# A change to a kernel

A Trainium2 kernel in Tile. Each change is traced through the code before it is run; then its result is given, and at the end why.

## The inputs

The reference program's inputs, by name, type and shape:

~~~text
x: float32 [32, 512, 32, 32]
L0_conv_w1: float32 [1024, 512]
L0_conv_w2: float32 [512, 1024]
L1_conv_kernels: float32 [512, 16, 3, 3]
L2_conv_in_w: float32 [512, 512]
L2_conv_in_b: float32 [512]
L2_conv_c1_w: float32 [256, 256]
L2_conv_c1_b: float32 [256]
L2_conv_c2_w: float32 [256, 256, 2, 2]
L2_conv_c2_b: float32 [256]
L2_conv_c3_w: float32 [256, 256, 2, 2]
L2_conv_c3_b: float32 [256]
L2_conv_out_w: float32 [512, 256]
L2_conv_out_b: float32 [512]
L2_conv_xw1: float32 [40, 256]
L2_conv_dtw1: float32 [256, 8]
L2_conv_dtb1: float32 [256]
L2_conv_Al1: float32 [256, 16]
L2_conv_Dv1: float32 [256]
L2_conv_g1: float32 [256]
L2_conv_be1: float32 [256]
L2_conv_xw2: float32 [40, 256]
L2_conv_dtw2: float32 [256, 8]
L2_conv_dtb2: float32 [256]
L2_conv_Al2: float32 [256, 16]
L2_conv_Dv2: float32 [256]
L2_conv_g2: float32 [256]
L2_conv_be2: float32 [256]
L2_conv_xw3: float32 [40, 256]
L2_conv_dtw3: float32 [256, 8]
L2_conv_dtb3: float32 [256]
L2_conv_Al3: float32 [256, 16]
L2_conv_Dv3: float32 [256]
L2_conv_g3: float32 [256]
L2_conv_be3: float32 [256]
L3_conv_w_offset: float32 [3, 1, 3]
L3_conv_w_deform: float32 [3]
L3_conv_b_deform: float32 []
~~~

## The kernel

This version passes the check below. Parts that the changes do not touch are left out, as marked.

~~~python
from contextlib import ExitStack
import concourse.bass as bass
import concourse.tile as tile
from concourse import mybir
from concourse._compat import with_exitstack
from concourse.masks import make_identity
F32 = mybir.dt.float32
BF16 = mybir.dt.bfloat16
AF = mybir.ActivationFunctionType
ALU = mybir.AluOpType
P = 128
CT = 4
HW = 1024
# ... lines 14 to 21 left out
HB = 512
# ... lines 23 to 27 left out
FRONT = (30.9, 63.6)
INPUTS = (109.0, 112.0)
Z = (86.2, 90.1)
DOWN = 114.3
LOWER = (11.8, 36.0)
FINE1 = (21.1, 47.3)
FINE0 = (55.2, 78.2)
OUTPUT = (112.5, 123.5)
BACK = (65.7, 148.5)
SPECTRA = (51.7, 128.4)
# ... lines 38 to 40 left out
FRONT_E = (45.0, 45.0)
INPUTS_E = 8.0
LOWER_E = (0.0, 24.0)
EVACUATE = 85.0
LN_LATE = 10.1
B_AHEAD, A_AHEAD, L_AHEAD, DB_AHEAD = 5.8, 5.9, 14.7, 1.3
# ... lines 47 to 53 stand in the diff
        self.kept = 0
        self.subs = {}
class Op:
    def __init__(self, seq, key, eng, dur, fn, size):
        self.seq, self.key, self.eng, self.dur, self.fn, self.size = seq, key, eng, dur, fn, size
        self.waits, self.users, self.acq, self.bufs = 0, [], [], []
        self.part = 0
        self.start = self.end = None
class Plan:
# ... lines 63 to 71 left out
    def op(self, eng, dur, fn, r=(), w=(), key=0.0, acq=(), size=0):
# ... lines 73 to 75 left out
        if eng == "PE":
            dur *= PE_RATE
        o = Op(len(self.ops), key, eng, dur, fn, size)
        o.cross = self.cross
        before, touched = {}, {}
# ... lines 81 to 110 left out
    def order(self):
# ... lines 112 to 120 left out
        ready = {e: [] for e in engines}
# ... lines 122 to 141 left out
        while events:
            now = events[0][0]
            touched = set()
            while events and events[0][0] <= now:
# ... lines 146 to 149 left out
                elif kind == 1:
                    touched.add(o)
# ... lines 152 to 164 left out
            while again:
                again = False
                for e in engines:
                    while idle[e] <= now and ready[e]:
                        _, _, o = heapq.heappop(ready[e])
# ... lines 170 to 203 left out
def between(order):
    pe = [o for o in order if o.eng == "PE"]
    ends = {}
    for i, o in enumerate(pe):
        for b in o.bufs:
            if b.kept:
                ends.setdefault((b, o.part), [i, i])[1] = i
    opens = {v[0]: k for k, v in ends.items()}
    spare, line = {}, []
    for i, (o, after) in enumerate(zip(pe[:-1], pe[1:])):
        if i in opens:
            line.append(opens[i])
        line = [b for b in line if ends[b][1] > i]
        gap = after.start - o.start - o.dur
        if line and gap > KEEP_MIN:
            b, part = max(line, key=lambda k: k[0].kept)
            lo = part * b.kept
# ... lines 221 to 235 stand in the diff
def kernel_body(ctx: ExitStack, tc: tile.TileContext, t: dict, out: bass.AP):
    nc = tc.nc
    x = t["x"]
    B = x.shape[0]
    const = ctx.enter_context(tc.tile_pool(name="const", bufs=1))
# ... lines 241 to 245 left out
    shapes = {
# ... lines 247 to 257 left out
        "xd": ([P, HB], F32, 1, False),
        "g2": ([P, 2, HB], F32, 4, False),
        "sx": ([P, 2, HW], F32, 1, False),
# ... lines 261 to 263 left out
        "dg": ([P, P], F32, 1, True),
        "sv": ([P, 16, 2], F32, 2, True),
        "dt": ([P, 2, HW], F32, 4, True),
        "cb": ([P, HW], F32, 2, True),
        "da": ([P, HW], F32, 2, True),
        "yv": ([P, HW], F32, 2, True),
        "yc": ([P, 256], F32, 1, True),
        "ln": ([P, 2, HB], F32, 1, True),
# ... lines 272 to 279 left out
    banks = {"mm": ([P, HB], 2, False), "pb": ([P, HW], 2, True), "y0": ([P, HB], 1, True), "y1b": ([P, HB], 1, True)}
    scratch = {
        "xr": ([P, CT, HW], 5), "xo": ([P, CT, HW], 3), "zs": ([2, P, HW], 4), "fs": ([2, P, HW], 4),
# ... lines 283 to 306 left out
    for w in tiles["sv"]:
# ... lines 308 to 356 left out
    sel_b = const.tile([96, 4, P], BF16, name="sel_b")
    none_b = const.tile([96, P], BF16, name="none_b")
    nc.vector.memset(none_b, 0.0)
    def bcast_load(name, n):
        w = const.tile([P, n], F32, name=f"w_{name}")
        later(w, t[name].to_broadcast([P, n]))
# ... lines 363 to 373 left out
    halves = [slice(h * HB, (h + 1) * HB) for h in range(2)]
    def flat(ap):
        names = " ".join("abcd"[: len(ap.shape) - 1])
        return ap.rearrange(f"p {names} -> p ({names})")
    def mm():
        return pl.buf("mm")
    def pe(fn, dur, r, w, key, acq=()):
        return pl.op("PE", dur, fn, r, w, key, acq)
    def act(fn, n, r, w, key, ptr=False, acq=()):
        return pl.op("ACT", t_act(n, ptr), fn, r, w, key, acq)
    def dve(fn, n, r, w, key, acq=()):
        return pl.op("DVE", t_dve(n), fn, r, w, key, acq)
    def pool(fn, n, r, w, key, acq=()):
        return pl.op("POOL", t_pool(n), fn, r, w, key, acq)
    def dma(fn, size, r, w, key, acq=()):
# ... lines 389 to 391 left out
    def bn(sm, o, src, key, read):
        for h in range(2):
            dve(
                lambda h=h: nc.vector.bn_stats(
                    sm.t[:, o + 6 * h : o + 6 * h + 6], src()[:, halves[h]]
                ),
                HB, read, [(sm, (o, h))], key,
# ... lines 399 to 405 stand in the diff
            lambda: nc.gpsimd.tensor_tensor(dst(), v(), mhalf[:, 0:n], ALU.pow), 240, bufs, bufs, key
        )
    def group_stats(mean, var, gm, rstd, q, w, key, read, write, n=CT):
        ps = mm()
# ... lines 410 to 414 left out
        act(lambda: nc.scalar.copy(gm(), ps.t[:, 0:n]), n, [ps], write, key)
        act(lambda: nc.scalar.activation(q(), q(), AF.Square), n, write, write, key)
        p2 = mm()
        def sums():
            nc.tensor.matmul(p2.t[:, 0:n], lhsT=gavg, rhs=q(), start=True, stop=False)
            nc.tensor.matmul(p2.t[:, 0:n], lhsT=gavg, rhs=var(), start=False, stop=True)
        pe(sums, 0.59, [*read, *write], [p2], key)
        dve(lambda: nc.vector.tensor_scalar_add(w(), p2.t[:, 0:n], 1e-5), n, [p2], write, key)
        root(rstd, w, n, write, key)
    def sigmoid_to(dst, v, e, n, read, write, key, bias=0.0):
        act(
            lambda: nc.scalar.activation(e(), v(), AF.Exp, scale=-1.0, bias=bias), n, read, write, key
        )
        act(lambda: nc.scalar.activation(e(), e(), AF.Copy, bias=1.0), n, write, write, key)
        dve(lambda: nc.vector.reciprocal(dst(), e()), n, write, write, key)
# ... lines 430 to 436 stand in the diff
        cw, ix, sf, w, in2 = pl.buf("cb"), pl.buf("cb"), pl.buf("xd"), pl.buf("wt"), pl.buf(None)
        dma(lambda: nc.sync.dma_start(cw.t[:, 0:512], flat(t["c1_w"])), P * 2048, [], [cw], key)
        dma(lambda: nc.sync.dma_start(ix.t, flat(t["in_wx"])), P * 4096, [], [ix], key)
        def in_all():
# ... lines 441 to 445 left out
        for i in range(0, len(late), 4):
            def go(part=late[i : i + 4]):
                for f in part:
                    f()
            pl.op("SP", 4 * T_DMA, go, [], [(ready, i)], key, size=P * 1024)
        dma(lambda: nc.sync.dma_start(sf.t[0:96], flat(t["sel_b"])), P * 2048, [], [sf], key)
        dve(lambda: nc.vector.tensor_copy(flat(sel_b), sf.t[0:96]), HB, [sf], [(ready, "b")], key)
        for k in range(CT):
            ps = mm()
            def product(ps=ps, k=k):
                for j in range(2):
                    nc.tensor.matmul(
                        ps.t[:, 0:256], lhsT=ix.t[:, j * HB + k * P : j * HB + (k + 1) * P],
# ... lines 459 to 463 left out
        ps = mm()
# ... lines 465 to 471 left out
        late_ = [(ready, i) for i in range(0, len(late), 4)]
        pe(biases, 0.6, [cw, *late_], [ps], key)
        dve(lambda: nc.vector.tensor_add(c_b[0], c_b[0], ps.t[:, 0:2]), 2, [ps, *late_], [(ready, "c")], key)
        for i, al in enumerate(A):
            act(lambda al=al: nc.scalar.activation(al, al, AF.Exp), 32, late_, [(ready, ("A", i))], key)
            act(lambda al=al: nc.scalar.mul(al, al, -1.0), 32, [(ready, ("A", i))], [(ready, ("A", i))], key)
        act(lambda: nc.scalar.mul(nb_def, nb_def, -1.0), 1, late_, [(ready, "d")], key)
        for i in range(3):
            for k in range(3):
                def tap(i=i, k=k):
                    o = band[:, i, 2 - k : 2 - k + P]
                    nc.vector.scalar_tensor_tensor(
                        o, in0=ident, scalar=w_off[:, 3 * i + k : 3 * i + k + 1], in1=o,
                        op0=ALU.mult, op1=ALU.add,
                    )
                dve(tap, P, [*late_, (ready, ("w", i))], [(ready, ("w", i))], key)
        for i in (1, 2):
            terms = (BE[1], BE[1], BE[0], BE[1]) if i == 1 else (BE[2], BE[2])
            pool(
                lambda i=i, z=terms: nc.gpsimd.tensor_add(besum[i], z[0], z[1]), 2, late_,
                [(ready, ("e", i))], key,
            )
            for z in terms[2:]:
                pool(
                    lambda i=i, z=z: nc.gpsimd.tensor_add(besum[i], besum[i], z), 2,
                    [(ready, ("e", i))], [(ready, ("e", i))], key,
                )
        return in2
    def spectra(b, k0, k1):
        for c in range(CT):
            key = k0 + (k1 - k0) * c / CT
            sx, sm = pl.buf("sx" if b else "dt"), pl.buf("sms")
            st = (stats[b][0], (b, c))
# ... lines 505 to 508 left out
            a, z = (sx, 0), [(sx, (1, h)) for h in range(2)]
            dma(
                lambda b=b, c=c, sx=sx: nc.sync.dma_start(sx.t[:, 0, :], xv[b, :, c, :]),
                P * HW * 4, [], [a], key,
            )
            dma(
                lambda b=b, c=c, sx=sx: nc.sync.dma_start(sx.t[:, 1, :], t["xt"][b, c]),
                P * HW * 4, [], z, key,
            )
            bn(sm, 0, lambda sx=sx: sx.t[:, 0, :], key, [a])
            gs = (sm, "g")
            group_stats(
                cols(12), cols(13), s(0), s(1), cols(14), cols(15), key, [(sm, (0, 2))], [gs, st], 1,
            )
            act(
                lambda b=b, c=c, sm=sm: nc.scalar.copy(stat(b)[:, 3:5, c], sm.t[:, 12:14]), 2,
                [(sm, (0, 2))], [st], key,
            )
            dve(
# ... lines 528 to 534 stand in the diff
                    ps = mm()
                    def turn(ps=ps, h=h, sx=sx):
                        for j in range(4):
                            i = (h * 4 + j) * P
                            nc.tensor.transpose(
                                ps.t[:, j * P : (j + 1) * P], sx.t[:, 0, i : i + P], ident
                            )
                    pe(turn, 0.8, [a], [ps], key)
                    act(
                        lambda ps=ps, h=h, sx=sx: nc.scalar.copy(sx.t[:, 1, halves[h]], ps.t), HB,
                        [ps], [z[h]], key,
                    )
                for h in range(2):
                    ps = mm()
                    def dcts(ps=ps, h=h, sx=sx):
                        for j in range(4):
                            i = (h * 4 + j) * P
                            nc.tensor.matmul(
                                ps.t[:, j * P : (j + 1) * P], lhsT=sx.t[:, 1, i : i + P], rhs=dct,
                                start=True, stop=True,
                            )
                    pe(dcts, 1.15, [z[h], st if step else (sm, (0, 2))], [ps], key)
                    if step == 0:
                        def put(ps=ps, h=h, sx=sx):
                            dst = sx.t[:, 0, :].rearrange("p (k r) -> p r k", k=IMG)
                            nc.scalar.copy(
                                dst[:, h * 16 : (h + 1) * 16, :],
                                ps.t.rearrange("p (r k) -> p r k", k=IMG),
                            )
                        act(put, 1000, [ps], [a], key, True)
                    else:
                        act(
                            lambda ps=ps, h=h, sx=sx, sm=sm, s=s: nc.scalar.activation(
# ... lines 568 to 580 stand in the diff
                        lambda sx=sx, sm=sm: nc.scalar.activation(
                            sx.t[:, 0, 0:IMG], sx.t[:, 0, 0:IMG], AF.Identity, bias=sm.t[:, 16:17]
                        ),
                        IMG, [gs, a], [a], key, True,
                    )
            g2 = (sm, "s")
            pool(
                lambda sm=sm: nc.gpsimd.tensor_add(sm.t[:, 24:26], sm.t[:, 20:22], sm.t[:, 22:24]), 2,
                [g2], [g2], key,
            )
            def tiny(o, i, by, f, op0, sm=sm, key=key, g2=g2):
                dve(
# ... lines 593 to 599 stand in the diff
            dve(
                lambda sm=sm: nc.vector.tensor_scalar_add(sm.t[:, 34:35], sm.t[:, 34:35], 1e-6), 1,
                [g2], [g2], key,
            )
            root(cols(35), cols(34), 1, [g2], key)
            tiny(36, 24, 35, -1.0 / HW, ALU.mult)
            act(
                lambda sm=sm, sx=sx: nc.scalar.activation(
# ... lines 608 to 614 stand in the diff
                    stat(b)[:, 2, c : c + 1], sm.t[:, 37:38], 1.0 / HW
                ),
                1, [g2], [st], key,
            )
    def weights(b, first="dt"):
        w = pl.buf("wt" if b else first)
        return w, lambda: w.t if b else w.t.rearrange("p a l -> p (a l)")
    def channel_weights(b0, n, key):
        sm = pl.buf("smw")
        sg = stats[b0][0]
        st = [(sg, (b, c)) for b in range(b0, b0 + n) for c in range(CT)]
        def hid(k):
            return sm.t[:, k * n : (k + 1) * n]
        for h in range(2):
            w, wf = weights(b0, "f1")
            dma(
                lambda wf=wf, h=h: nc.sync.dma_start(
                    wf().rearrange("p (c m) -> p c m", c=CT), t["w1"][:, :, h * HB : (h + 1) * HB]
# ... lines 633 to 636 left out
            for m in range(4):
                def up(wf=wf, ps=ps, m=m):
                    for c in range(CT):
                        nc.tensor.matmul(
                            ps.t[:, m * n : (m + 1) * n],
                            lhsT=wf()[:, c * HB + m * P : c * HB + (m + 1) * P],
                            rhs=sg.t[:, 0:n, 2, c], start=(c == 0), stop=(c == CT - 1),
                        )
                pe(up, 1.28, [w, *st], [ps], key)
# ... lines 646 to 651 left out
        for h in range(2):
            w, wf = weights(b0, ("y1", "sx")[h])
# ... lines 654 to 671 left out
            sigmoid_to(
# ... lines 673 to 675 left out
                [(sm, "e"), *st], key,
# ... lines 677 to 688 left out
    def front(b, S, k0, k1):
        xb = pl.buf("x")
        sm = pl.buf("smf")
        st = [(stats[b][0], (b, c)) for c in range(CT)]
# ... lines 693 to 712 left out
        sk, ps = pl.buf("smk"), mm()
        def blocks(ps=ps):
# ... lines 715 to 722 left out
        act(lambda ps=ps: nc.scalar.copy(sk.t[:, 0:48], ps.t[0:96, 0:48]), 48, [ps], [(sk, 0)], k0)
# ... lines 724 to 736 left out
        xr = S["xr"] = pl.buf("xr")
        sn = pl.buf("smn")
        for c in range(CT):
            key = k0 + (k1 - k0) * (c + 0.3) / (CT + 1)
# ... lines 741 to 750 left out
            act(
                lambda ps=ps, wk=wk: nc.scalar.copy(
# ... lines 753 to 756 left out
            pool(
                lambda wk=wk, c=c: g.tensor_mul(
                    wk.t[0:96], wk.t[0:96], by_block(0)[:, :, c : c + 1].to_broadcast([96, 4, 96])
# ... lines 760 to 764 left out
            pool(
                lambda c=c, centre=centre: g.tensor_mul(
                    centre(),
                    ident[32:64, 32:64].rearrange("p (o m) -> p o m", o=1).to_broadcast([32, 4, 32]),
                    by_block(2)[32:64, :, c : c + 1].to_broadcast([32, 4, 32]),
# ... lines 770 to 778 left out
            for h in range(2):
# ... lines 780 to 788 left out
                for n, dy in enumerate((1, 0, 2)):
# ... lines 790 to 800 left out
                                start=(n == 0), stop=(n == 2),
                            )
                    pe(conv, 1.12, [wk, pk], [ps], key, [xb])
                act(
                    lambda c=c, h=h, ps=ps: nc.scalar.activation(
# ... lines 806 to 819 stand in the diff
        def n_(i):
            return lambda: sn.t[:, 4 * i : 4 * i + 4]
        moments(n_, mean1, f(0), sn, key, [sm], st)
        gm, rstd, o2, q2, w2 = (n_(i) for i in range(4, 9))
        group_stats(f(0), n_(2), gm, rstd, q2, w2, key, [sn, *st], [sn])
        pool(lambda: g.tensor_mul(o2(), gm(), rstd()), 4, [sn], [sn], key)
        act(lambda: nc.scalar.activation(o2(), o2(), AF.Copy, scale=-1.0), 4, [sn], [sn], key)
        for c in range(CT):
            def xc(c=c):
                return xb.t[:, c, :]
            affine(xc, xc, col(rstd, c), col(o2, c), [sn, (xb, c)], [(xb, c)], key)
        S["hn"] = xb
    def dense(w, rhs, m, cols, reads, ps, key, acq=(), opened=False):
# ... lines 833 to 839 left out
    def down_conv(lv, f, side, S, key):
        n = side * side
        w, wf = weights(S["b"])
        dma(lambda: nc.sync.dma_start(wf(), flat(t[f"c{lv}_w"])), P * 8192, [], [w], key)
        fo = pl.buf(f"f{lv}")
        for m in range(2):
            ps = mm()
            for k in range(2):
                for q0 in (0, 2):
                    def part(m=m, k=k, q0=q0, ps=ps):
# ... lines 850 to 858 left out
                    pe(part, 2 * max(0.93 * t_mm(n), 0.285), [w, f], [ps], key, [fo])
            act(
                lambda m=m, ps=ps: nc.scalar.activation(
                    fo.t[:, m, :], ps.t[:, 0:n], AF.Identity, bias=c_b[lv - 1][:, m : m + 1]
# ... lines 863 to 865 left out
        S[lv] = fo
    def scan_inputs(S, k0, k1, kz, kd):
        def at(i):
            return k0 + (k1 - k0) * i
        xb = S["hn"]
        hn = [lambda c=c: xb.t[:, c, :] for c in range(CT)]
        xc = [(xb, c) for c in range(CT)]
        w = pl.buf("wt")
        dma(lambda: nc.sync.dma_start(w.t, in2_d), P * 8192, [in2, ready], [w], at(0) - 5)
        def in_w(k):
            return w.t[:, k * HB : (k + 1) * HB]
        zd = S["zs"] = pl.buf("zs")
        f1 = S[1] = pl.buf("f1")
        for m in range(2):
            for h, cols in enumerate(halves):
                ps = mm()
                dense(in_w, hn, m, cols, ([w], xc), ps, at(0.25 * (2 * m + h)), [f1])
                act(
# ... lines 884 to 886 left out
                    HB, [ps], [(f1, (m, h))], at(0.25 * (2 * m + h)), True,
                )
        fs = S["fs"] = pl.buf("fs")
# ... lines 890 to 894 left out
        gs = [pl.buf("g2") for _ in range(2)]
# ... lines 896 to 906 left out
        key = kz[1]
# ... lines 908 to 919 left out
    def prepare(lv, f, n, pre, k0, k1, gs, acq=()):
# ... lines 921 to 924 left out
        for h, s0 in enumerate(range(0, n, w)):
# ... lines 926 to 961 left out
            if n == HW:
                gs, parts = [pl.buf("g2") for _ in range(2)], []
# ... lines 964 to 984 left out
    def halfs(g, w):
        k = 1 if w == HB else 2
        return flat(g.t)[:, 0 : 2 * k * w].rearrange("p (i a l) -> p i a l", i=k, a=2)
# ... lines 988 to 994 left out
    def softplus(parts, key):
        once = dict.fromkeys((g, w) for g, _, _, w, *_ in parts)
        looked_up(
            "softplus",
            [
                (
# ... lines 1001 to 1003 left out
                    max(2 * w, HB) if w < HB else w,
# ... lines 1005 to 1027 left out
    def layer_norm(lv, yv, ybufs, to, tobufs, n, key):
        ln, ps = pl.buf("ln"), mm()
        def mean(ps, of, bufs):
            for d in range(2):
                pe(
# ... lines 1033 to 1035 left out
                    t_mm(n), bufs, [ps], key, [ln, *(b[0] for b in tobufs)],
# ... lines 1037 to 1039 left out
        mean(ps, yv, ybufs)
        for d in range(2):
            dve(lambda d=d: nc.vector.tensor_sub(yv(d), yv(d), ps.t[:, 0:n]), n, [ps, ybufs[d]], [ybufs[d]], key)
            act(lambda d=d: nc.scalar.activation(sq(d), yv(d), AF.Square), n, [ybufs[d]], [(ln, d)], key)
        p2 = mm()
        mean(p2, sq, [(ln, 0), (ln, 1)])
        act(
            lambda: nc.scalar.activation(sq(0), p2.t[:, 0:n], AF.Ln, bias=eps5), n, [p2], [(ln, 0)], key,
            True,
        )
        act(lambda: nc.scalar.activation(p2.t[:, 0:n], sq(0), AF.Exp, scale=-0.5), n, [(ln, 0)], [p2], key)
        for d in range(2):
            dve(
                lambda d=d: nc.vector.scalar_tensor_tensor(
# ... lines 1054 to 1060 stand in the diff
            for h in range(2):
                for a in range(2):
                    def go(d=d, h=h, a=a):
                        o = y1.t[:, d, halves[h]].rearrange("p (r a k b) -> p r a k b", a=2, k=16, b=2)
                        i = y2.t[:, d, :].rearrange("p (r k o) -> p r k o", k=16, o=1)
                        nc.gpsimd.tensor_add(
                            o[:, :, a], o[:, :, a],
                            i[:, 8 * h : 8 * h + 8].to_broadcast([P, 8, 16, 2]),
                        )
                    pool(go, 256, [(y1, (d, h)), (y2, d)], [(y1, (d, h))], key)
    def summed(ps, n, parts, below, side, reads, key, acq=()):
# ... lines 1072 to 1082 left out
        def go():
            o = ps.t[:, 0:n].rearrange("p (r a k b) -> p r a k b", a=2, k=k, b=2)
            i = below().rearrange("p (r k o) -> p r k o", k=k, o=1).to_broadcast([P, k, k, 2])
# ... lines 1086 to 1088 left out
    def scan(h, da, db, rev):
        v = [z[:, ::-1] if rev else z for z in (h, da, db)]
        nc.vector.tensor_tensor_scan(v[0], v[1], v[2], 0.0, ALU.mult, ALU.add)
    def skip_weights(lv, d, key):
        dg = pl.buf("dg")
        act(
            lambda: nc.scalar.activation(dg.t, ident, AF.Copy, scale=Dv[lv][:, d : d + 1]), P, [ready],
            [dg], key, True,
        )
        return dg
    class Clock:
        def __init__(self, b, u):
# ... lines 1101 to 1106 stand in the diff
        if rev:
            raised(S["y1"], S["y2"], ck.key())
        pl.cross = pl.CROSS
# ... lines 1110 to 1117 stand in the diff
                z = pl.buf("dt")
                dt.append(z)
                spread(
                    lambda z=z: z.t, lambda i, ch=ch: dd.t[:, ch, :].rearrange("a c l -> c a l"),
                    P * HW * 8, [(dd, (d, h)) for h in range(2)], [z], ck.key(L_AHEAD - q),
                )
            for n, k in enumerate(range(NS // NQ) if d == 0 else reversed(range(NS // NQ))):
                cb = cbs[k] if d and n < 2 else pl.buf("cb")
                if cb is not cbs.get(k):
                    cbs[k] = cb
                    spread(
                        lambda cb=cb: cb.t,
                        lambda i, k=k: cd.t[k * NQ + i : k * NQ + i + 1].to_broadcast([32, HW]),
# ... lines 1131 to 1133 left out
                for q in range(4):
                    g = d * 4 + q
                    pb, da, h = pl.buf("pb"), pl.buf("da"), pl.buf("h")
                    def bcast(pb=pb, k=k):
                        for cols in halves:
                            nc.tensor.matmul(
                                pb.t[:, cols], lhsT=sel_b[:, k, :], rhs=sb.t[:, cols],
# ... lines 1141 to 1143 left out
                    act(
                        lambda da=da, z=dt[q], k=k, g=g: nc.scalar.activation(
                            da.t, z.t[:, 1, :], AF.Exp, scale=A[lv][:, k, g : g + 1]
                        ),
                        HW, [dt[q]], [da], ck.key(A_AHEAD), True,
# ... lines 1149 to 1153 left out
                    pl.op(
                        "DVE", 2.21, lambda h=h, da=da, pb=pb: scan(h.t, da.t, pb.t, rev), [da, pb], [h],
# ... lines 1156 to 1160 left out
                    )
                    hs.append(h)
                    ck.u += 1
                for i, cols in enumerate(halves):
                    def add(i=i, cols=cols, hs=hs, acc=acc, n=n):
# ... lines 1166 to 1172 stand in the diff
            yv.append(y)
            dma(
                lambda y=y, d=d: nc.sync.dma_start(y.t, f.t[d]), P * HW * 4, [(f, d)],
                [(y, 0), (y, 1)], ck.key(8),
            )
            dg = skip_weights(lv, d, ck.key(8))
            for i, cols in enumerate(halves):
                pe(
                    lambda i=i, cols=cols, acc=acc, y=y, dg=dg: nc.tensor.matmul(
                        acc[i].t, lhsT=dg.t, rhs=y.t[:, cols], start=False, stop=True
                    ),
                    t_mm(HB), [dg, (y, i)], [acc[i]], ck.key(2),
                )
                act(
                    lambda i=i, cols=cols, acc=acc, y=y: nc.scalar.copy(y.t[:, cols], acc[i].t), HB,
                    [acc[i]], [(y, i)], ck.key(3),
                )
        pl.cross = pl.BESIDE
        if not rev:
            S["y1"] = pl.buf("y1")
        y1 = S["y1"]
        for i, cols in enumerate(halves):
# ... lines 1195 to 1200 left out
            layer_norm(
                lv, yc, yb, yc if rev else yo, yb if rev else ob, HB, ck.key() + (0.0 if rev else LN_LATE)
# ... lines 1203 to 1205 left out
            g = pl.buf("g2")
            for d in range(2):
                dma(
                    lambda d=d, g=g, cols=cols: nc.sync.dma_start(g.t[:, d, :], S["zs"].t[d, :, cols]),
                    P * 2048, [(S["zs"], (d, i)), yb[d]], [(g, d)], ck.key(),
                )
                pool(
                    lambda d=d, yo=yo, yc=yc: nc.gpsimd.tensor_add(yo(d), yo(d), yc(d)), HB,
                    [yb[d], ob[d]], [ob[d]], ck.key(),
                )
                pool(
                    lambda d=d, yo=yo, g=g: nc.gpsimd.tensor_mul(yo(d), yo(d), g.t[:, d, :]), HB,
                    [ob[d], (g, d)], [ob[d]], ck.key(),
                )
    def both(lv, f, pre, ysum, below, n, ck):
        sb, cd, dd = pre.pop(f"{lv}_{n}")
        pl.cross = pl.CROSS
        nk = HW // (4 * n)
        cb = pl.buf("cb")
        def cbv():
            return cb.t[:, 0 : 4 * n].rearrange("p (k l) -> p k l", k=4)
        spread(
            cbv,
            lambda i: cd.t.rearrange("(k i) l -> i k l", i=NQ)[i : i + 1].to_broadcast([32, 4, n]),
# ... lines 1230 to 1237 stand in the diff
            return z.rearrange("p (k q l) -> p k q l", k=nk, q=4)
        o = [P, nk, 4, n]
        for d in range(2):
            dt = pl.buf("dt")
            def quads(a, dt=dt):
# ... lines 1243 to 1249 left out
            for k0 in range(0, 4, nk):
                pb = pl.buf("pb")
                def bcast(pb=pb, k0=k0):
                    for h in range(2):
                        if nk == 1:
                            src = sb.t.rearrange("p (o l) -> p o l", o=1).to_broadcast([96, 2, n])
                            nc.tensor.matmul(
                                pb.t[:, halves[h]].rearrange("p (o l) -> p o l", o=2),
                                lhsT=sel_b[:, k0, :], rhs=src, start=True, stop=True,
                            )
                            continue
                        for k in range(h * nk // 2, (h + 1) * nk // 2):
                            src = sb.t.rearrange("p (o l) -> p o l", o=1).to_broadcast([96, 4, n])
                            nc.tensor.matmul(
                                pieces(pb.t)[:, k, :, :], lhsT=sel_b[:, k0 + k, :], rhs=src,
                                start=True, stop=True,
                            )
                pe(bcast, 0.55 if nk == 1 else 0.58, [sb], [pb], ck.key(CB_AHEAD))
                dve(
                    lambda pb=pb, quads=quads: nc.vector.tensor_mul(
                        pieces(pb.t),
                        quads(0).rearrange("p (o q) l -> p o q l", o=1).to_broadcast(o),
# ... lines 1272 to 1275 left out
                if nk > 1:
                    pr = pl.buf("da")
                    pool(
                        lambda pr=pr, quads=quads, k0=k0, d=d: nc.gpsimd.tensor_mul(
                            pieces(pr.t),
                            quads(1).rearrange("p (o q) l -> p o q l", o=1).to_broadcast(o),
                            A[lv][:, k0 : k0 + nk, d * 4 : d * 4 + 4]
                            .rearrange("p k (q o) -> p k q o", o=1).to_broadcast(o),
# ... lines 1284 to 1286 left out
                da, sv = pl.buf("da"), pl.buf("sv")
                def ends(da=da):
                    return pieces(da.t).rearrange("p k q l -> p (k q) l")
                if nk > 1:
                    act(
                        lambda da=da, pr=pr: nc.scalar.activation(da.t, pr.t, AF.Exp), HW, [pr], [(da, 0)],
                        ck.key(6),
                    )
                else:
                    for q in range(4):
                        g = d * 4 + q
                        act(
                            lambda da=da, quads=quads, q=q, g=g, k0=k0: nc.scalar.activation(
                                pieces(da.t)[:, 0, q, :], quads(1)[:, q, :], AF.Exp,
                                scale=A[lv][:, k0, g : g + 1],
# ... lines 1302 to 1318 stand in the diff
                    pl.op(
                        "DVE", 2.21, lambda h=h, da=da, pb=pb, r=r: scan(h.t, da.t, pb.t, r == 1),
                        [da, pb], [h], ck.key(),
                    )
                    pool(
                        lambda h=h, k0=k0: nc.gpsimd.tensor_mul(
                            pieces(h.t), pieces(h.t),
                            cbv()[:, k0 : k0 + nk, :].rearrange("p k (o l) -> p k o l", o=1).to_broadcast(o),
                        ),
                        HW, [h, cb], [h], ck.key(),
                    )
                    def add(h=h, r=r, k0=k0, d=d):
                        for k in range(nk):
                            for q in range(4):
# ... lines 1333 to 1350 stand in the diff
        for r in range(2):
            act(
                lambda r=r: nc.scalar.copy(yvv()[:, :, r, :], accv(r)[:, :, 0:n]), 2 * n, [acc[r]],
                [(y, 0), (y, 1)], ck.key(E_AHEAD),
            )
# ... lines 1356 to 1359 left out
        layer_norm(lv, yd, yb, yd, yb, 2 * n, ck.key())
        for d in range(2):
# ... lines 1362 to 1367 left out
            act(
                lambda d=d, ps=ps: nc.scalar.activation(
                    ysum.t[:, d, :], ps.t[:, 0:n], AF.Identity, bias=besum[lv][:, d : d + 1]
# ... lines 1371 to 1373 left out
    def coarse(S, pre, ck):
        y3, y2 = pl.buf("y3"), pl.buf("y2")
        both(2, S[3], pre, y3, None, 64, ck)
        both(1, S[2], pre, y2, y3, 256, ck)
        S["y2"] = y2
    def output(S, k0, k1):
        y1 = S["y1"]
        sm = S["smb"] = pl.buf("smb")
        xo = S["xo"] = pl.buf("xo")
        st = [(stats[S["b"]][0], (S["b"], c)) for c in range(CT)]
        def v(i):
            return lambda: sm.t[:, 4 * i : 4 * i + 4]
        near = lambda: stat(S["b"])[:, 0, :]
        act(
            lambda: nc.scalar.activation(v(4)(), near(), AF.Copy, scale=-1.0), 4, st, [(sm, "b")], k0
        )
        for m in range(CT):
            key = k0 + (k1 - k0) * m / CT
            xt, g = pl.buf("t4" if S["b"] < B - 1 else "h"), pl.buf("g2")
            dma(
                lambda m=m, xt=xt: nc.sync.dma_start(xt.t, S["xr"].t[:, m, :]), P * HW * 4,
                [(S["xr"], m), (y1, (0, 0))], [xt], key,
            )
            for h, cols in enumerate(halves):
                ps = mm()
                dense(
                    lambda k: out_w[:, k, :], [lambda d=d: y1.t[:, d, :] for d in range(2)], m, cols,
                    ([xt], [(y1, (d, h)) for d in range(2)]), ps, key, [g],
                )
                act(
                    lambda m=m, h=h, ps=ps, g=g: nc.scalar.activation(
# ... lines 1405 to 1411 stand in the diff
                [(g, 0), (g, 1), xt], [xt], key,
            )
            act(
                lambda m=m, xt=xt, g=g: nc.scalar.activation(
# ... lines 1416 to 1422 stand in the diff
                key,
            )
        g = nc.gpsimd
        inv = 1.0 / HW
        pool(lambda: g.tensor_add(v(1)(), v(0)(), v(1)()), 4, [sm], [sm], k1)
        act(lambda: nc.scalar.activation(v(1)(), v(1)(), AF.Copy, scale=inv), 4, [sm], [sm], k1)
        act(lambda: nc.scalar.activation(v(2)(), v(2)(), AF.Copy, scale=inv), 4, [sm], [sm], k1)
        pool(lambda: g.tensor_add(v(0)(), v(1)(), near()), 4, [sm, *st], [sm], k1)
        pool(lambda: g.tensor_mul(v(1)(), v(1)(), v(1)()), 4, [sm], [sm], k1)
        pool(lambda: g.tensor_sub(v(2)(), v(2)(), v(1)()), 4, [sm], [sm], k1)
    def back(b, S, k0, k1):
        sm, xo = S["smb"], S["xo"]
        def at(i):
            return k0 + (k1 - k0) * i
# ... lines 1437 to 1447 left out
        pool(
            lambda: g.tensor_mul(
                wy().rearrange("p (i c) -> p i c", i=3),
                yv().rearrange("p (o c) -> p o c", o=1).to_broadcast([P, 3, CT]),
                w_def.rearrange("p (i o) -> p i o", o=1).to_broadcast([P, 3, CT]),
# ... lines 1453 to 1455 left out
        for i in range(3):
            key = at(0.2 + 0.6 * i / 3)
            ps, gts = mm(), [pl.buf("g2") for _ in range(2)]
            def places(ps=ps, i=i):
                for c in range(CT):
                    nc.tensor.matmul(
                        ps.t[:, c * P : (c + 1) * P], lhsT=posbase[:, 3, c : c + 1].to_broadcast([P, P]),
                        rhs=ident, start=(c == 0), stop=False,
                    )
                for c in range(CT):
                    m0, m1 = int(c == 0), P + 2 - int(c == CT - 1)
                    nc.tensor.matmul(
                        ps.t[:, c * P - 1 + m0 : c * P - 1 + m1], lhsT=yv()[:, c : c + 1].to_broadcast([P, P]),
# ... lines 1469 to 1471 left out
            for j in range(CT):
                act(
# ... lines 1474 to 1476 left out
                    HB, [ps], [(gts[j // 2], j % 2)], key, True,
                )
            for gt in gts:
                act(
                    lambda gt=gt: nc.scalar.activation(flat(gt.t), flat(gt.t), AF.Relu, bias=1.0, scale=-1.0),
# ... lines 1482 to 1484 left out
            def contract(pr=pr, gts=gts, i=i):
                for j in range(CT):
                    nc.tensor.matmul(
                        pr.t[32 * j : 32 * j + 32, :],
                        lhsT=wy()[:, CT * i + j : CT * i + j + 1].to_broadcast([P, 32]),
# ... lines 1490 to 1492 left out
            act(
                lambda pr=pr, gt=gts[0]: nc.scalar.copy(gt.t[:, 0, :], pr.t), HB, [pr], [(gts[0], 0)], key,
# ... lines 1495 to 1503 left out
            if i == 0:
                act(lambda pt=pt: nc.scalar.copy(av(), pt.t[:, 0:CT]), 4, [pt], [(sm, "v")], key)
# ... lines 1506 to 1514 left out
        for c in range(CT):
            xt = pl.buf("t4" if b < B - 1 else "h")
            dma(
                lambda c=c, xt=xt: nc.sync.dma_start(xt.t, xo.t[:, c, :]), P * HW * 4, [(xo, c), *a_],
                [xt], at(0.9),
            )
            affine(
                lambda xt=xt: xt.t, lambda xt=xt: xt.t, lambda c=c: s()[:, c : c + 1],
                lambda c=c: o()[:, c : c + 1], [*a_, xt], [xt], at(0.9),
            )
            dma(lambda c=c, xt=xt: nc.sync.dma_start(ov[b, :, c, :], xt.t), P * HW * 4, [xt], [], at(0.9))
    groups, b = [], 0
    while b < B:
        n = min(1 if b < 2 else 2 if b < 4 else GROUP, B - b)
        groups.append((b, n))
        b += n
    def weights_for(b):
        for b0, n in groups:
            if b0 == b:
                sg = pl.buf("sg")
                stats.update({b0 + i: (sg, i) for i in range(n)})
                k = [-400.0, -350.0, -350.0] if b == 0 else [-60.0, -20.0, -20.0]
# ... lines 1537 to 1563 stand in the diff
        softplus(parts, k1)
        coarse(st[b], pre[b], ck)
    in2 = constants(-390.0)
    begin(0)
    level(0, 0, -255.0, -240.0)
    begin(1)
# ... lines 1570 to 1595 stand in the diff
    with tc.manual_schedule():
        for o in order:
            for b in o.acq:
                b.t = tiles[b.ring][b.slot]
            o.fn()
            n, b, lo = spare.get(o, (0, None, 0))
            for _ in range(n):
                nc.tensor.matmul(
                    b.t[:, lo : lo + b.kept], lhsT=none_b, rhs=flat(sel_b)[:, 0 : b.kept], start=False, stop=False
                )
def layout(inputs):
# ... lines 1607 to 1611 left out
    B = a["x"].shape[0]
    r = {"x": np.ascontiguousarray(a["x"].reshape(B, 512, HW))}
    q = a["x"].reshape(B, CT, P, HW // P, P).transpose(0, 1, 4, 3, 2)
    r["xt"] = np.ascontiguousarray(q).reshape(B, CT, P, HW)
    r["w1"] = tiled(a["L0_conv_w1"].T)
    r["w2"] = tiled(a["L0_conv_w2"].T)
    xp = np.zeros((B, 512, 1 + 34 * WIDE + 1), np.float32)
    xp[:, :, 1 + WIDE : 1 + 33 * WIDE].reshape(B, 512, IMG, WIDE)[..., :IMG] = a["x"].reshape(
        B, 512, IMG, IMG
# ... lines 1621 to 1654 left out
    r["sel_b"] = np.zeros((3, 32, 4, P), f)
    r["sel_b"][:, :NS] = e
    r["sel_b"] = r["sel_b"].reshape(96, 4, P)
# ... lines 1658 to 1679 left out
~~~

## The check

Each version is built for the chip and then run in the instruction-level simulator with its race detector on. The run must end, and the outputs must be finite and agree with the reference within bounds. A version can fail by a data race, a semaphore race, a deadlock, NaN or inf, wrong values, a read of memory that it has not written, or a refusal by the build. The simulator fills memory that was never written with NaN and refuses most reads of bytes that still belong to an earlier tile. Tile gives a tile its slot at its first write; tiles of one tag take their slots in the order in which the code first writes them, while other ready work may be reordered; a deadlock over slots is found when the kernel is built.

## Change 1, to the kernel above

~~~diff
--- before.py
+++ after.py
@@ -47,7 +47,8 @@
 C_AHEAD, Y_AHEAD, F_AHEAD, E_AHEAD = 5.0, 2.0, 8.0, 3.0
 CC_AHEAD, CL_AHEAD, CA_AHEAD, CP_AHEAD = 5.0, 7.0, 6.0, 6.0
 CB_AHEAD, CD_AHEAD = 5.8, 1.3
-PE_RATE = 0.9
+PE_RATE = 1.0
+O_AHEAD = 6.0
 class Buf:
     def __init__(self, ring, tile_=None):
         self.ring, self.t, self.key, self.left, self.slot = ring, tile_, None, 0, None
@@ -221,15 +222,19 @@
             spare[o] = int(gap * KEEP_SHARE / (KEEP_UNIT * b.kept / HB)), b, lo
     return spare
 KEEP_MIN, KEEP_SHARE, KEEP_UNIT = 0.3, 0.8, 0.213
+STAGES = ("FRONT", "INPUTS", "DOWN", "LOWER", "FINE1", "FINE0", "OUTPUT", "BACK", "SPECTRA", "WEIGHTS")
+PHASE = {n: (0.0, 0.0, 0.0, 0.0) for n in STAGES}
+FIRST = {n: (0.0, 0.0, 0.0, 0.0, 0.0, 0.0) for n in STAGES}
+FINAL = {n: (0.0, 0.0, 0.0) for n in STAGES}
 T_DMA = 0.42
 T_TABLE = 1.3
 BASE_SET = "natural_log_exp_and_others"
 def t_mm(n, count=1):
     return count * (0.06 + 1.02 * n / 512)
 def t_dve(n):
-    return 0.11 + n / 970
+    return 0.06 + n / 957
 def t_act(n, ptr=False):
-    return 0.125 + n / 1180 + (0.06 if ptr else 0.0) + (0.06 if n > 1000 else 0.0)
+    return 0.125 + n / 1180 + (0.06 if ptr else 0.0)
 def t_pool(n):
     return (0.12 + 2.16 * n / 1000) if n > 50 else 0.16 if n else 0.08
 @with_exitstack
@@ -399,7 +404,7 @@
             )
         dve(
             lambda: nc.vector.bn_aggr(sm.t[:, o + 12 : o + 14], sm.t[:, o : o + 12]),
-            8, [(sm, (o, 0)), (sm, (o, 1))], [(sm, (o, 2))], key,
+            8 + 55, [(sm, (o, 0)), (sm, (o, 1))], [(sm, (o, 2))], key,
         )
     def root(dst, v, n, bufs, key):
         pool(
@@ -430,7 +435,7 @@
     def affine(dst, src, s, o, r, w, key):
         act(
             lambda: nc.scalar.activation(dst(), src(), AF.Identity, bias=o(), scale=s()),
-            HW, r, w, key, True,
+            HW + 90, r, w, key, True,
         )
     ready = pl.buf(None)
     def constants(key):
@@ -528,7 +533,7 @@
                 lambda sm=sm, b=b, c=c: nc.vector.tensor_scalar(
                     sm.t[:, 16:17], stat(b)[:, 0, c : c + 1], -2.0 * IMG, None, ALU.mult
                 ),
-                1, [st], [gs], key,
+                1 + 55, [st], [gs], key,
             )
             for step in range(2):
                 for h in range(2 * step):
@@ -568,13 +573,13 @@
                                 sx.t[:, 0, halves[h]], ps.t, AF.Copy, scale=s(1)(),
                                 accum_out=sm.t[:, 20 + 2 * h : 21 + 2 * h],
                             ),
-                            HB, [ps, st], [(sx, (0, h)), (sm, "s")], key, True,
+                            HB + 70, [ps, st], [(sx, (0, h)), (sm, "s")], key, True,
                         )
                         act(
                             lambda ps=ps, h=h, sx=sx, sm=sm, s=s: nc.scalar.activation(
                                 ps.t, ps.t, AF.Square, scale=s(1)(), accum_out=sm.t[:, 21 + 2 * h : 22 + 2 * h]
                             ),
-                            HB, [ps, st], [ps, (sm, "s")], key, True,
+                            HB + 70, [ps, st], [ps, (sm, "s")], key, True,
                         )
                 if step == 0:
                     act(
@@ -593,7 +598,7 @@
                     lambda: nc.vector.tensor_scalar(
                         sm.t[:, o : o + 1], sm.t[:, i : i + 1], sm.t[:, by : by + 1], f, op0, ALU.mult
                     ),
-                    1, [g2], [g2], key,
+                    1 + 55, [g2], [g2], key,
                 )
             tiny(26, 24, 24, -1.0 / HW, ALU.mult)
             tiny(34, 26, 25, 1.0 / HW, ALU.add)
@@ -608,7 +613,7 @@
                     sx.t[:, 0, :], sx.t[:, 0, :], AF.Identity, bias=sm.t[:, 36:37],
                     scale=sm.t[:, 35:36], accum_out=sm.t[:, 37:38],
                 ),
-                HW, [g2, (sx, (0, 0)), (sx, (0, 1))], [a, (sx, (0, 0)), (sx, (0, 1)), g2], key, True,
+                HW + 170, [g2, (sx, (0, 0)), (sx, (0, 1))], [a, (sx, (0, 0)), (sx, (0, 1)), g2], key, True,
             )
             act(
                 lambda sm=sm, b=b, c=c: nc.scalar.mul(
@@ -806,14 +811,14 @@
                         xb.t[:, c, halves[h]], ps.t, AF.Identity, bias=o()[:, c : c + 1],
                         accum_out=sn.t[:, 4 * h + c : 4 * h + c + 1],
                     ),
-                    HB, [ps, sm], [(xb, c), (sn, (0, c, h))], key, True,
+                    HB + 70, [ps, sm], [(xb, c), (sn, (0, c, h))], key, True,
                 )
                 act(
                     lambda c=c, h=h, ps=ps: nc.scalar.activation(
                         ps.t, ps.t, AF.Square, bias=q()[:, c : c + 1],
                         accum_out=sn.t[:, 8 + 4 * h + c : 9 + 4 * h + c],
                     ),
-                    HB, [ps, sm], [ps, (sn, (1, c, h))], key, True,
+                    HB + 70, [ps, sm], [ps, (sn, (1, c, h))], key, True,
                 )
             dma(lambda c=c: nc.sync.dma_start(xr.t[:, c, :], xb.t[:, c, :]), P * HW * 4, [(xb, c)], [(xr, c)], key)
         key = k0 + (k1 - k0) * (CT + 0.5) / (CT + 1)
@@ -1054,7 +1059,7 @@
                     to(d), in0=yv(d), scalar=G[lv][:, d : d + 1], in1=p2.t[:, 0:n],
                     op0=ALU.mult, op1=ALU.mult,
                 ),
-                n, [p2, ybufs[d]], [tobufs[d]], key,
+                n + 55, [p2, ybufs[d]], [tobufs[d]], key,
             )
     def raised(y1, y2, key):
         for d in range(2):
@@ -1101,6 +1106,17 @@
             self.b, self.u = b, u
         def key(self, ahead=0):
             return 100.0 * self.b + 100.0 * (self.u - ahead) / UNITS
+    def opening(acc, key):
+        for b in acc:
+            b.kept = HB
+            pe(
+                lambda b=b: nc.tensor.matmul(
+                    b.t.rearrange("p (o l) -> p o l", l=P), lhsT=none_b,
+                    rhs=none_b.rearrange("p (o l) -> p o l", o=1).to_broadcast([96, HB // P, P]),
+                    start=True, stop=False,
+                ),
+                0.22, [(ready, "b")], [b], key,
+            )
     def fine(lv, f, pre, S, rev, ck):
         sb, cd, dd = pre.pop(f"{lv}_{HW}")
         pl.cross = pl.BESIDE
@@ -1110,8 +1126,7 @@
         yv, cbs = [], {}
         for d in range(2):
             acc = [pl.buf("y0"), pl.buf("y1b")]
-            for b in acc:
-                b.kept = HB
+            opening(acc, ck.key(O_AHEAD))
             dt = []
             for q in range(4):
                 ch = slice((d * 4 + q) * 32, (d * 4 + q + 1) * 32)
@@ -1166,7 +1181,7 @@
                         for q in range(4):
                             nc.tensor.matmul(
                                 acc[i].t[q * 32 : (q + 1) * 32, :], lhsT=sel_y, rhs=hs[q].t[:, cols],
-                                start=(n == 0), stop=False,
+                                start=False, stop=False,
                             )
                     pe(add, 1.3, hs, [acc[i]], ck.key(Y_AHEAD))
             y = pl.buf("yv")
@@ -1230,8 +1245,7 @@
             P * 4 * n * 4, [cd], [cb], ck.key(CC_AHEAD),
         )
         acc = [pl.buf("y0"), pl.buf("y1b")]
-        for b in acc:
-            b.kept = n if n == 256 else 0
+        opening(acc, ck.key(O_AHEAD))
         def accv(r):
             return acc[r].t.rearrange("p (d l) -> p d l", d=2)
         def pieces(z):
@@ -1302,17 +1316,20 @@
                             ),
                             n, [(dt, 1)], [(da, q)], ck.key(6), True,
                         )
-                pool(
-                    lambda sv=sv, ends=ends: nc.gpsimd.tensor_copy(sv.t[:, 0 : 4 * nk, 0:1], ends()[:, :, 0:1]),
-                    4, [da], [sv], ck.key(6),
-                )
-                pool(lambda ends=ends: nc.gpsimd.memset(ends()[:, :, 0:1], 0.0), 0, [sv], [da], ck.key(6))
+                act(
+                    lambda sv=sv, ends=ends: nc.scalar.copy(sv.t[:, 0 : 4 * nk, 0:1], ends()[:, :, 0:1]),
+                    4 * nk, [da], [sv], ck.key(6),
+                )
+                act(
+                    lambda sv=sv, ends=ends: nc.scalar.copy(ends()[:, :, 0:1], sv.t[:, 0 : 4 * nk, 1:2]),
+                    4 * nk, [sv], [da], ck.key(6),
+                )
                 for r in range(2):
                     h = pl.buf("h")
                     if r:
                         dve(
-                            lambda sv=sv, ends=ends: nc.vector.tensor_copy(
-                                ends()[:, :, 0 : n : n - 1], sv.t[:, 0 : 4 * nk, :]
+                            lambda sv=sv, ends=ends: nc.vector.tensor_max(
+                                ends()[:, :, 0 : n : n - 1], sv.t[:, 0 : 4 * nk, :], sv.t[:, 0 : 4 * nk, :]
                             ),
                             8 * nk, [sv], [da], ck.key(),
                         )
@@ -1333,18 +1350,18 @@
                                 nc.tensor.matmul(
                                     accv(r)[q * 32 : (q + 1) * 32, d, 0:n], lhsT=sel_y,
                                     rhs=pieces(h.t)[:, k, q, :],
-                                    start=(k0 + k == 0), stop=False,
+                                    start=False, stop=False,
                                 )
-                    pe(add, 0.6 if nk == 1 else 0.69, [h], [acc[r]], ck.key(Y_AHEAD)).part = d
+                    pe(add, 0.6 if nk == 1 else 0.69, [h], [acc[r]], ck.key(Y_AHEAD))
                     ck.u += 1
             dg = skip_weights(lv, d, ck.key(F_AHEAD))
             for r in range(2):
                 pe(
                     lambda r=r, d=d, dg=dg: nc.tensor.matmul(
-                        accv(r)[:, d, 0:n], lhsT=dg.t, rhs=f.t[:, d, :], start=False, stop=True
+                        accv(r)[:, d, 0:n], lhsT=dg.t, rhs=f.t[:, d, :], start=False, stop=(d == 1)
                     ),
                     max(t_mm(n), 0.29), [f, dg], [acc[r]], ck.key(Y_AHEAD),
-                ).part = d
+                )
         y = pl.buf("yv" if n > 64 else "yc")
         def yvv():
             return y.t[:, 0 : 4 * n].rearrange("p (d r l) -> p d r l", d=2, r=2)
@@ -1405,7 +1422,7 @@
                         g.t[:, h, :], ps.t, AF.Identity, bias=out_b[:, m : m + 1],
                         accum_out=sm.t[:, 4 * h + m : 4 * h + m + 1],
                     ),
-                    HB, [ps], [(g, h), (sm, (0, m, h))], key, True,
+                    HB + 70, [ps], [(g, h), (sm, (0, m, h))], key, True,
                 )
             pool(
                 lambda xt=xt, g=g: nc.gpsimd.tensor_add(xt.t, xt.t, flat(g.t)), HW,
@@ -1416,7 +1433,7 @@
                     flat(g.t), xt.t, AF.Square, bias=v(4)()[:, m : m + 1],
                     accum_out=sm.t[:, 8 + m : 9 + m],
                 ),
-                HW, [xt, (sm, "b")], [(g, 0), (g, 1), (sm, (1, m))], key, True,
+                HW + 170, [xt, (sm, "b")], [(g, 0), (g, 1), (sm, (1, m))], key, True,
             )
             dma(
                 lambda m=m, xt=xt: nc.sync.dma_start(xo.t[:, m, :], xt.t), P * HW * 4, [xt], [(xo, m)],
@@ -1537,27 +1554,42 @@
                 for i in range(n):
                     if b > 1:
                         p0 = 100.0 * (b - 3 - n + i)
-                        k = [max(p0 + v, -20.0) for v in SPECTRA] + [100.0 * (b - 3) + SPECTRA[1]]
-                    spectra(b0 + i, k[0], k[1])
-                channel_weights(b0, n, k[2])
+                        k = [
+                            -20.0 if b0 + i < 7 else p0 + SPECTRA[0],
+                            -20.0 if b0 + i < 6 else p0 + SPECTRA[1],
+                            100.0 * (b - 3) + SPECTRA[1],
+                        ]
+                    m = moved("SPECTRA", b0 + i)
+                    spectra(b0 + i, k[0] + m, k[1] + m)
+                channel_weights(b0, n, k[2] + moved("WEIGHTS", b0))
+    def moved(n, b):
+        k = PHASE[n][b % 4]
+        if b < len(FIRST[n]):
+            return k + FIRST[n][b]
+        return k + (FINAL[n][b - B] if B - b <= len(FINAL[n]) else 0.0)
     st, pre = [{"b": b} for b in range(B)], [{} for _ in range(B)]
     def begin(b):
         if b >= B:
             return
         weights_for(b)
         if b == 0:
-            front(b, st[b], -340.0, -310.0)
+            m = moved("FRONT", 0)
+            front(b, st[b], -340.0 + m, -310.0 + m)
             scan_inputs(st[b], -310.0, -300.0, (Z_0, Z_0), DOWN_0)
             return
         p0 = 100.0 * (b - 2)
         e = 1.0 if b < OWN else 0.5 if b == OWN else 0.0
-        f, i = e * FRONT_E[0], e * INPUTS_E
+        f, i = e * FRONT_E[0] + moved("FRONT", b), e * INPUTS_E + moved("INPUTS", b)
         front(b, st[b], p0 + f + FRONT[0], p0 + f + FRONT[1])
         p0 += i
-        scan_inputs(st[b], p0 + INPUTS[0], p0 + INPUTS[1], (p0 + Z[0], p0 + Z[1]), p0 + DOWN)
+        scan_inputs(st[b], p0 + INPUTS[0], p0 + INPUTS[1], (p0 + Z[0], p0 + Z[1]), p0 + DOWN + moved("DOWN", b))
     def level(lv, b, k0, k1):
+        m = moved("FINE1" if lv else "FINE0", b)
+        k0, k1 = k0 + m, k1 + m
         prepare(lv, st[b][1], HW, pre[b], k0, k1, None)
     def lower(b, k0, k1, ck):
+        m = moved("LOWER", b)
+        k0, k1 = k0 + m, k1 + m
         gs = [pl.buf("g2") for _ in range(2)]
         parts = prepare(2, st[b][3], 64, pre[b], k0, k0 + 0.25 * (k1 - k0), gs[:1], gs)
         parts += prepare(1, st[b][2], 256, pre[b], k0 + 0.25 * (k1 - k0), k1, gs[1:])
@@ -1570,26 +1602,28 @@
     for b in range(B):
         S, p0 = st[b], 100.0 * b
         own = b < OWN
-        u = -32 if own else 0
+        u = (-28 if b else -32) if own else 0
         if own:
             p0 += 100.0 * u / UNITS
         fine(0, S["fs"], pre[b], S, False, Clock(b, u))
         if own:
             k = LOWER_E if b else LOWER_0
             p1 = p0 if b else 0.0
-            lower(b, p1 + k[0], p1 + k[1], Clock(b, u + 32))
+            lower(b, p1 + k[0], p1 + k[1], Clock(b, u + 33))
         elif b + 1 < B:
             lower(b + 1, p0 + LOWER[0], p0 + LOWER[1], Clock(b, 32))
         level(1, b, p0 + FINE1[0], p0 + FINE1[1])
-        fine(1, S["fs"], pre[b], S, True, Clock(b, u + 52))
+        fine(1, S["fs"], pre[b], S, True, Clock(b, u + (54 if own else 52)))
         if own and b + 1 == OWN and b + 1 < B:
             lower(b + 1, p0 + 65.0, p0 + 85.0, Clock(b, u + 87))
         begin(b + 2)
         if b + 1 < B:
             q0 = p0 if b + 1 < OWN else 100.0 * b
             level(0, b + 1, q0 + FINE0[0], q0 + FINE0[1])
-        output(S, p0 + OUTPUT[0], p0 + OUTPUT[1])
-        back(b, S, p0 + BACK[0], p0 + BACK[1])
+        m = moved("OUTPUT", b)
+        output(S, p0 + OUTPUT[0] + m, p0 + OUTPUT[1] + m)
+        m = moved("BACK", b)
+        back(b, S, p0 + BACK[0] + m, p0 + BACK[1] + m)
     order = pl.order()
     nc.plan = pl
     spare = between(order)
~~~

### Trace

1. Hunks in order.
   - `PE_RATE` becomes 1.0 and `O_AHEAD = 6.0` is new. `PHASE`, `FIRST` and `FINAL`, keyed by the names in `STAGES`, are zero tables. `t_dve` and `t_act` are re-costed.
   - `bn_aggr`, `affine`, spectra, front, `layer_norm` and `output` get other durations only.
   - New `opening(acc, key)`: a zero matmul into banks `y0` and `y1b` (tile `[P, HB]`, 2 KiB per partition).
   - `fine`: `opening` replaces the `kept` loop, and `add` uses `start=False`.
   - `both`: `opening` is added, `kept` is always HB, `add` uses `start=False`, the skip matmul uses `stop=(d == 1)`, and `.part` is gone.
   - `both`: the save and clear of `ends` move from POOL to ACT, and the restore becomes `tensor_max`.
   - Spectra keys are rewritten, `moved` is added, and stage keys and `Clock` starts change (-28, +33, +54).

2. Opening operands. `lhsT=none_b` is `[96, 128]` bf16. The rhs is `none_b` viewed `[96, 1, 128]` and broadcast to `[96, 4, 128]`. The output is `b.t.rearrange("p (o l) -> p o l", l=P)`, which is `[128, 4, 128]`. Free count is 512 on both sides and the output is fp32 in exactly one bank. `none_b` is filled by `nc.vector.memset(none_b, 0.0)` before the plan. The product is finite zero on all 128 partitions, so this is a legal matmul with written operands.

3. Written bits in `fine`. Is any column added to with a stale bit? `start=True` covers four quadrants and 512 columns, so the Trainium skill's PSUM page gives bits cleared, then overwritten by 0 and set. First trip n=0: q=0 writes partitions 0..31 with `start=False` and adds onto 0. q=3 does so on 96..127. Middle trip n=2 adds, and n=3 adds. Then the `dg` matmul has `start=False, stop=True`. The sums equal those of the old `start=(n == 0)`.

4. Order of `opening` against `add`. Both name `acc[i]` as a write, and `opening` is recorded first, so the plan keeps them in sequence. Both are on PE, where the skill's PSUM page says matmuls start and complete in program order. Emission runs under `manual_schedule()` in plan order. Closed.

5. `both`, n=64: `nk = 1024 // 256 = 4`, so `k0` is 0 only. Half d=0 is columns 0..63 and d=1 is columns 256..319. With the opening, k=0 adds onto 0 and k=1..3 add. At d=1 no matmul has `start=True`, so nothing clears the bits of d=0. n=256: `nk = 1`, `k0` = 0..3, columns 0..255 and 256..511, same result. The old form needed a start per d and this one does not.

6. `stop=(d == 1)`: columns of d=0 never see a stop, while `nc.scalar.copy(yvv()[:, :, r, :], accv(r)[:, :, 0:n])` reads both halves. The PSUM page says the last-matmul flag has no effect on data or bits. The opened group spans the whole bank, and its final PE write for each r carries the stop. The values are complete. Whether a checker keeps stop state per column is not shown, so a small doubt stays.

7. Spare matmuls in `between`. With part always 0, the key is `(b, 0)`, `lo = 0` and `kept = 512`. They write `b.t[:, 0:512]` using `none_b` and `flat(sel_b)[:, 0:512]`, with `start=False`. `sel_b` is `[96, 4, 128]`, so 512 columns exist. Could one land before the bank is opened? `opens` is keyed on the first PE op of b, now the opening, and the spare follows it. Could one land after the last? `line = [b for b in line if ends[b][1] > i]` drops it. They add zero on set bits. For n=64, columns 64..255 also hold zeros from the opening. `sel_b` is finite by then because the opening reads `(ready, "b")`, whose writer is the `tensor_copy` into `sel_b`. No disturbance.

8. Slots of `y0` and `y1b`: one each. Does the earlier acquisition at 6 units make a cycle? `fine` uses 2·4·4 = 32 units, n=64 uses 4 and n=256 uses 16.
   - With start u: fine 0 opens at u-6 and u+10. Lower starts at u+33 and opens at u+27, then its second at u+31. Fine 1 at u+54 opens at u+48 and u+64.
   - The keys rise in program order, so no later accumulator is keyed ahead of an earlier one. Each opening waits for the ACT copies of its predecessor, which do not depend on it.
   - y0 and y1b are opened in the same order by each user.

9. `Clock` starts. UNITS is left out; 32 + 20 + 32 = 84 is consistent with the old offsets. For b=0, fine 1 spans 22..54 and b=1 starts at -28, that is 56. For b=1 fine 1 spans 26..58, and, if `b + 1 == OWN` there, `lower(b + 1, ..., Clock(b, u + 87))` starts at 59. If a third sample were `own`, its fine 0 would start at 56 and cross by 2 units. `OWN` is in left-out lines. Even then, the y0 openings of the two stages are at 50 and 36, still in order. The planner's handling of other rings is left out.

10. `sv` and `ends`. The old clear was a memset of column 0; the new one copies `sv.t[:, 0:4*nk, 1:2]`. Who writes `sv[..., 1]`? The passing restore already reads `sv.t[:, 0:4*nk, :]` into columns 0 and n-1, so component 1 is defined over the same rows. For the reversed scan the last column must be 0, the same need as the forward first column. The loop `for w in tiles["sv"]` before the plan touches those persistent tiles; its body is left out. The first ACT op writes component 0 only, so component 1 survives slot reuse. Row counts are 16 of 16 for n=64 and 4 for n=256.

11. Ordering of that exchange. ACT save: reads `[da]`, writes `[sv]`. ACT clear: reads `[sv]`, writes `[da]`. Both are recorded ops on tiles, so Tile places the wait needed between them. The r=0 scan reads `da` afterwards. The DVE restore writes `[da]` after that scan. `tensor_max(x, x)` returns x, with out and inputs all `[P, 4nk, 2]` fp32 in SBUF. Both inputs are one tile, so they start in the same quadrant. Values unchanged.

12. `moved`: it is defined after `weights_for` but before `begin(0)` calls it. `FIRST` has 6 entries. `FINAL[n][b - B]` is indexed -3..-1 only where `B - b <= 3`. `PHASE[n][b % 4]` has 4. Every name used is in `STAGES`: FRONT, INPUTS, DOWN, LOWER, FINE1, FINE0, OUTPUT, BACK, SPECTRA, WEIGHTS. All return 0.0.

13. Spectra keys: for group b=4 with n=4, sample 7 has p0 = 0, giving 51.7 and 128.4 as before. Sample 6 has p0 = -100, giving -20 and 28.4 as before. Samples 4 and 5 give -20 and -20, as the old `max` did. Durations change plan order and the number of spare matmuls; data dependences remain recorded. No SBUF tile is added.

14. Weighing. The riskiest new access is the `start=False` add into `acc`, closed by the full-bank `start=True` zero matmul recorded before it. The residue is the planner meeting a slot cycle under new durations in left-out code, and the missing stop on d=0. Neither follows from a printed line, so the forecast is that the version passes.

Verdict before the run: it passes the check (chance of passing: 85 in 100).

### Result

The version passed the check.

## Why change 1 passed

A near version read memory that it had not written, or went out of bounds:

~~~text
RuntimeError: Attempt to read data for sbuf tensor sel_b_209 (id: 95) accessed memory that's uninitialized
~~~

From that version to this one:

~~~diff
--- before.py
+++ after.py
@@ -1111,6 +1111,10 @@
             b.kept = HB
             pe(
-                lambda b=b: nc.tensor.matmul(b.t, lhsT=none_b, rhs=flat(sel_b), start=True, stop=False),
-                0.22, [], [b], key,
+                lambda b=b: nc.tensor.matmul(
+                    b.t.rearrange("p (o l) -> p o l", l=P), lhsT=none_b,
+                    rhs=none_b.rearrange("p (o l) -> p o l", o=1).to_broadcast([96, HB // P, P]),
+                    start=True, stop=False,
+                ),
+                0.22, [(ready, "b")], [b], key,
             )
     def fine(lv, f, pre, S, rev, ck):
~~~

The weakest place is the opening matmul. It is the first PE op on each accumulator bank, and for the first stage no slot holder delays it. In the near version it was planned with the read list `[]` while its operand was `rhs=flat(sel_b)`. Nothing tied it to `nc.vector.tensor_copy(flat(sel_b), sf.t[0:96])`, the op that fills `sel_b` and writes `(ready, "b")`. An idle PE could take it despite its late key, and `o.fn()` then emits the read ahead of the write. The message names `sel_b_209` as uninitialized. It does not name the reader: likely the opening, since a spare matmul from `between`, which also reads `flat(sel_b)[:, 0 : b.kept]`, runs only once the bank is open.

This version closes both. The opening reads only `none_b`, filled by `nc.vector.memset(none_b, 0.0)` before any planned op. Its read list `[(ready, "b")]` places it after the copy, so every spare, which must follow its bank's opening, finds `sel_b` written. The deciding rule comes from the code: the plan orders an op only by the buffers it declares, and emission follows that order. The message shows the cost of an undeclared read. Neither half of the edit was run alone.

On a chip. No chip run of this version is shown, and a pass in the simulator leaves that open.

The trace in hindsight. The forecast was right. Step 7 decided it: the opening "reads `(ready, "b")`", so the spares come after the copy into `sel_b`; step 2 covers the opening's own operand. The recount holds: 32, 4 and 16 units, openings at u+27 and u+31, columns 256..319. Step 14 ranked the `start=False` adds as riskiest, though the near failure was an early read of `sel_b`, likely by the opening. The pass settles, for the checker, the missing stop on d=0 in step 6 and the slot-cycle doubt of step 14. Step 9 rested on the left-out `UNITS` and `OWN`, step 10 on the left-out body of the `sv` loop, and step 13 took a group of four although `GROUP` is left out.

To carry over. When an op is added to a planner that orders work only by declared buffers, compare every tensor its lambda reads with its read list, and do the same for undeclared filler ops whose place depends on it.
